# A change to a kernel

A Trainium2 kernel in raw Bass. Each change is traced through the code before it is run; then its result is given, and at the end why.

## The inputs

From the reference program:

~~~python
kernel_name = 'mk_flamingo_gated_d4_seqx_r8_6b99dd'
~~~

The reference program's inputs, by name, type and shape:

~~~text
x: float32 [8, 256, 128]
ctx_1024: float32 [8, 512, 128]
itok_BxS_8_8191: int32 [8, 256]
itok_BxS2_1_8191: int32 [8, 512]
mask_BxSxS2_if1: int32 [8, 256, 512]
mask_SxS2_bk0: bool [256, 512]
mask_BxS2_bk1: bool [8, 512]
g_xattn: float32 [4]
g_ffn: float32 [4]
L0_xattn_Wq: float32 [128, 128]
L0_xattn_bq: float32 [128]
L0_xattn_Wk: float32 [128, 128]
L0_xattn_bk: float32 [128]
L0_xattn_Wv: float32 [128, 128]
L0_xattn_bv: float32 [128]
L0_xattn_Wo: float32 [128, 128]
L0_xattn_bo: float32 [128]
L0_ffn_Wg: float32 [128, 8]
L0_ffn_W1: float32 [8, 128, 512]
L0_ffn_b1: float32 [8, 512]
L0_ffn_W2: float32 [8, 512, 128]
L0_ffn_b2: float32 [8, 128]
L1_xattn_w_query: float32 [128, 16, 64]
L1_xattn_b_query: float32 [16, 1, 64]
L1_xattn_w_value: float32 [128, 16, 64]
L1_xattn_b_value: float32 [16, 1, 64]
L1_xattn_w_key: float32 [128, 16, 64]
L1_xattn_b_key: float32 [16, 1, 64]
L1_xattn_w_projection: float32 [16, 128, 64]
L1_xattn_b_projection: float32 [1, 128]
L1_ffn_rhs: float32 [128, 128]
L2_xattn_W_q: float32 [128, 128]
L2_xattn_W_k: float32 [128, 128]
L2_xattn_W_v: float32 [128, 128]
L2_xattn_W_o: float32 [128, 128]
L2_ffn_router_W: float32 [128, 15]
L2_ffn_router_b: float32 [15]
L2_ffn_sW1: float32 [128, 128]
L2_ffn_sb1: float32 [128]
L2_ffn_sW2: float32 [128, 128]
L2_ffn_sb2: float32 [128]
L2_ffn_eW1: float32 [15, 128, 128]
L2_ffn_eb1: float32 [15, 128]
L2_ffn_eW2: float32 [15, 128, 128]
L2_ffn_eb2: float32 [15, 128]
L3_xattn_Wq: float32 [128, 128]
L3_xattn_bq: float32 [128]
L3_xattn_Wk: float32 [128, 128]
L3_xattn_bk: float32 [128]
L3_xattn_Wv: float32 [128, 128]
L3_xattn_bv: float32 [128]
L3_xattn_Wo: float32 [128, 128]
L3_xattn_bo: float32 [128]
L3_ffn_weight: float32 [128, 128]
L3_ffn_bias: float32 [128]
~~~

## The kernel

This version passes the check below. Parts that the changes do not touch are left out, as marked.

~~~python
from contextlib import ExitStack
import numpy as np
import concourse.bass as bass
from concourse import mybir
P = 128
B, S, S2, D = 8, 256, 512, 128
NTILE = B * S // P
QT = S // P
KT = S2 // P
CHUNK = 512
NCHUNK = B * S // CHUNK
HEADS = 16
# ... lines 13 to 55 left out
        res.qkv_in, res.ctx_in = ph.sem("qkv_in"), [ph.sem(f"ctx_in{i}") for i in range(CTX_LOADS)]
# ... lines 57 to 119 left out
def norm_phase(nc, io, res, name, transposed=True, router=None):
# ... lines 121 to 193 left out
def layer0_attention(nc, io, res):
    scale = 1.0 / float(np.sqrt(L0_E))
# ... lines 196 to 200 left out
def attend_layer0(nc, io, res, outer, O, scale):
# ... lines 202 to 206 left out
    rows = L0_GROUPS * L0_HEADS
# ... lines 208 to 210 left out
    with Phase(nc, "a0a") as ph:
        first = ph.sb("first", [P, NTILE, 6 * rows])
# ... lines 213 to 244 left out
        res.stores = [(s, 96) for s in k_stored] + [(s, 16) for s in wk_stored + wv_stored]
# ... lines 246 to 259 left out
        with ph.block() as block:
# ... lines 261 to 314 left out
            def _(pe):
# ... lines 316 to 339 left out
                def bias(out, at, n):
# ... lines 341 to 413 left out
            def _(act):
# ... lines 415 to 420 left out
                def cut(n, l, part, first):
# ... lines 422 to 510 left out
def project_out(nc, io, res, ph, O, wo_name, bo_name, gate, constants):
    wo = ph.sb("wo", [P, D])
# ... lines 513 to 517 left out
    stats_done, aggr_done, zeroed = ph.sem("stats_done"), ph.sem("aggr_done"), ph.sem("zeroed")
# ... lines 519 to 588 left out
    def __init__(self, ph, io, res, E, top_k, w_name, b_name, constants=None):
        self.constants = constants
        self.io, self.res, self.E, self.top_k, self.w_name, self.b_name = io, res, E, top_k, w_name, b_name
# ... lines 592 to 601 left out
        self.w_in, self.logits, self.biased, self.topped, self.shifted, self.exped, self.summed, self.inverted, self.normed = (
            ph.sem(n) for n in ("router_in", "logits", "biased", "topped", "shifted", "exped", "summed", "inverted", "normed"))
# ... lines 604 to 654 left out
    def __init__(self, ph, res, chunks, banks=None):
        self.res, self.chunks = res, chunks
# ... lines 657 to 704 left out
    first, pair, inv = ph.sb("first", [P, E]), ph.sb("pair", [P, NTILE]), ph.sb("inv", [P, NTILE])
# ... lines 706 to 825 left out
def queued_experts(nc, io, res, xn_dram, y_dram, weight, token, target):
# ... lines 827 to 830 left out
    with Phase(nc, "f0e") as ph:
# ... lines 832 to 842 left out
        banks = [ph.ps(f"psY{i}", [P, CHUNK]) for i in range(2)]
# ... lines 844 to 849 left out
        weighted, added, zeroed, stats_done, aggr_done = ph.sem("weighted"), ph.sem("added"), ph.sem("zeroed"), ph.sem("stats_done"), ph.sem("aggr_done")
        with ph.block() as block:
            @block.sync
            def _(sp):
# ... lines 854 to 867 left out
                for c in range(NCHUNK):
                    rows = y_dram[2 * c * CHUNK:2 * (c + 1) * CHUNK]
# ... lines 870 to 996 left out
def layer2_experts(nc, io, res):
# ... lines 998 to 1001 left out
    with Phase(nc, "f2") as outer:
# ... lines 1003 to 1005 left out
        with Phase(nc, "f2e") as ph:
# ... lines 1007 to 1019 left out
            with ph.block() as block:
                @block.tensor
                def _(pe):
                    def hide(n):
# ... lines 1024 to 1028 left out
                        pe.matmul(psH[n % H_RING][:], w1[:, e, :], res.xnT[:, c * CHUNK:(c + 1) * CHUNK], start=True, stop=True).then_inc(hidden, 1)
# ... lines 1030 to 1076 left out
                def _(act):
                    router.scalar(act)
                    act.wait_ge(weights_in[0], 64)
                    for n in range(N):
# ... lines 1081 to 1084 left out
                        act.activation(hT[n % A_RING][:], psH[n % H_RING][:], ACT.Relu, bias=b1[:, e:e + 1]).then_inc(acted, 1)
                        if c == 0 and TURN_AT + LEAD <= e < TURN_AT + LEAD + NCHUNK:
                            k = e - TURN_AT - LEAD
                            act.wait_ge(c_turned, k + 1)
                            act.copy(cT[:, 4 * k:4 * k + 4, :], psB[0:E]).then_inc(c_copied, 1)
# ... lines 1090 to 1145 left out
                def _(sp):
                    first.rows(sp)
HEAD_E = D // HEADS
PAIRS = HEADS // 2
COMBOS = ((0, 0), (0, 1), (0, 2), (1, 0), (1, 1), (2, 0))
HEAD_ROWS = len(COMBOS) * HEAD_E
GROUP_ROWS = 64
RUNS = ((0, 3), (3, 5), (5, 6))
N_COPIES = 6
RING = 3
V_COLS = 32
SLOT = HEAD_E + 1
QUAD = 4
QUADS = HEADS // QUAD
HALF = HEADS // 2
# ... lines 1161 to 1171 stand in the diff
    def __init__(self, nc, ph):
        self.k_op = [ph.sb(f"k_op{i}", [P, PAIRS, S2], BF16) for i in range(RING)]
        self.q_op = [ph.sb(f"q_op{i}", [P, PAIRS, S], BF16) for i in range(RING)]
        self.values = [ph.sb(f"values{i}", [P, KT, HEADS, V_COLS]) for i in range(RING)]
        self.wq, self.wv, self.wo = ([ph.sb(f"{n}{i}", [P, D]) for i in range(2)] for n in ("wq", "wv", "wo"))
        self.bq, self.bv, self.bo = ph.sb("bq", [P, 1]), ph.sb("bv", [P, 1]), ph.sb("bo", [1, D])
        self.bqs, self.madd_first = ph.sb("bqs", [P, 1]), ph.sb("madd_first", [P, QT, S2], BF16)
        self.y_first, self.first_rest, self.first_parts = ph.sb("y_first", [P, S]), ph.sb("first_rest", [P, S]), ph.sb("first_parts", [P, 3, S], BF16)
        self.pos_scr = nc.dram_tensor("pos_parts", [B, 3, S2], BF16).ap()
    def load_keys(self, sp, ks, u, r, sem):
        one = bass.ds(u, 1)
        for j in range(2):
            for first, end in RUNS:
                rows_j = slice(j * GROUP_ROWS + first * HEAD_E, j * GROUP_ROWS + end * HEAD_E)
                sp.dma_start(self.k_op[r][rows_j].rearrange("p t k -> p (t k)"),
                             ks[one, j, 0:end - first].rearrange("o c e t k -> (o c e) (t k)")).then_inc(sem, 16)
    def load_ones(self, eng, at, res, sem):
        for k_op in self.k_op:
            for j in range(2):
                rows_j = slice(j * GROUP_ROWS + at, j * GROUP_ROWS + at + 3)
                eng.dma_start(k_op[rows_j].rearrange("p t (n k) -> p (t n) k", k=P),
                              res.onesb[0:3, :].unsqueeze(1).to_broadcast([3, PAIRS * S2 // P, P])).then_inc(sem, 16)
    def load_positions(self, sp, u, r, sem):
# ... lines 1195 to 1200 stand in the diff
class FirstQueries:
    def __init__(self, ph, nb, res, cfg, bank):
        self.nb, self.res, self.cfg, self.bank = nb, res, cfg, bank
        self.made, self.biased, self.cut = (ph.sem(f"first_{n}") for n in ("made", "biased", "cut"))
        nb.first_rows = ph.sem("first_rows")
    def tensor(self, pe):
        pe.matmul(self.bank[:, 0:S], self.nb.wq[self.cfg.keys][:], self.res.xnT[:, 0:S], start=True, stop=True).then_inc(self.made, 1)
    def scalar(self, act):
        act.wait_ge(self.made, 1)
        act.activation(self.nb.y_first[:], self.bank[:, 0:S], ACT.Identity, bias=self.nb.bqs[:] if self.cfg.q_bias else 0.0,
                       scale=self.cfg.scale).then_inc(self.biased, 1)
    def split(self, eng):
        nb, cut = self.nb, self.cut
        p0, p1, p2 = (nb.first_parts[:, k, :] for k in range(3))
        eng.wait_ge(self.biased, 1)
        eng.tensor_copy(p0, nb.y_first[:]).then_inc(cut, 1)
        eng.wait_ge(cut, 1)
        eng.tensor_tensor(nb.first_rest[:], nb.y_first[:], p0, ALU.subtract).then_inc(cut, 1)
        eng.wait_ge(cut, 2)
        eng.tensor_copy(p1, nb.first_rest[:]).then_inc(cut, 1)
# ... lines 1221 to 1233 stand in the diff
        self.var, self.r0, self.rr, self.half, self.rstd, self.away = (
            ph.sb(f"tail_{n}", [P, NTILE]) for n in ("var", "r0", "rr", "half", "rstd", "away"))
        self.std, self.ready, self.rooted = ph.sb("tail_std", [P, NTILE]), ph.sem("tail_ready"), ph.sem("tail_rooted")
        self.newton, self.shifted, self.by_act, self.by_pool = (ph.sem(f"tail_{n}") for n in ("newton", "shifted", "by_act", "by_pool"))
        self.turned, self.copied = ph.sem("tail_turned"), ph.sem("tail_copied")
    def moments(self, dve, c):
        four = slice(4 * c, 4 * c + 4)
        dve.tensor_scalar(self.var[:, four], self.res.mv[:, four, 1], LN_EPS, None, ALU.add).then_inc(self.ready, 1)
        dve.tensor_scalar(self.away[:, four], self.res.mv[:, four, 0], -1.0, None, ALU.mult).then_inc(self.ready, 1)
    def vector(self, dve, c):
        newton, four = self.newton, slice(4 * c, 4 * c + 4)
        var, r0, rr, half, rstd = (a[:, four] for a in (self.var, self.r0, self.rr, self.half, self.rstd))
# ... lines 1246 to 1254 left out
        res = self.res
# ... lines 1256 to 1263 left out
    def scalar(self, act, c):
        res = self.res
        act.wait_ge(self.newton, 4 * c + 4)
        for t in (4 * c, 4 * c + 1):
            act.activation(res.xn[:, t, :], res.X[:, t, :], ACT.Identity, bias=self.away[:, t:t + 1]).then_inc(self.shifted, 1)
        for k in range(2):
            t = 4 * c + k
            act.wait_ge(self.shifted, 2 * c + k + 1)
            act.activation(res.xn[:, t, :], res.xn[:, t, :], ACT.Copy, scale=self.rstd[:, t:t + 1]).then_inc(self.by_act, 1)
# ... lines 1273 to 1278 left out
    def copy(self, act, c):
        act.wait_ge(self.turned, c + 1)
        act.copy(self.res.xnT[:, c * CHUNK:(c + 1) * CHUNK], self.psT[c % 2][:]).then_inc(self.copied, 1)
class NarrowConstants:
    def __init__(self, ph, nb, keys, res):
        self.nb, self.res, self.ones_in = nb, res, ph.sem("ones_in")
        self.slopes, self.slopes_b = ph.sb("slopes", [9, HEADS, S]), ph.sb("slopes_b", [9, HEADS, S], BF16)
# ... lines 1286 to 1291 left out
        self.keys, nb.first_keys = keys, ph.sem("first_keys")
    def sync(self, sp, io):
        nb = self.nb
        sp.dma_start(self.pos[:], io["key_pos"]).then_inc(self.const_in, 16)
        sp.dma_start(self.slopes[:], io["c_slopes"]).then_inc(self.const_in, 16)
# ... lines 1297 to 1302 left out
        sp.dma_start(nb.bq[:], io["L3_bq"].unsqueeze(1)).then_inc(self.weights_in, 16)
        sp.dma_start(nb.bv[:], io["L3_bv"].unsqueeze(1)).then_inc(self.weights_in, 16)
        sp.dma_start(nb.bo[:], io["L3_bo"].unsqueeze(0)).then_inc(self.weights_in, 16)
# ... lines 1306 to 1310 left out
        for r in range(RING):
            for j in range(2):
                at = j * GROUP_ROWS + HEAD_ROWS
                sp.dma_start(nb.q_op[r][at:at + 9], self.slopes_b[:, j * PAIRS:(j + 1) * PAIRS, :]).then_inc(self.placed, 16)
# ... lines 1315 to 1319 left out
    def gpsimd(self, pool):
        p0, p1, p2 = (self.pos_parts[:, k, :] for k in range(3))
        cut = self.pos_cut
        pool.wait_ge(self.const_in, 32)
        pool.tensor_copy(self.posf[:], self.pos[:]).then_inc(cut, 1)
        pool.wait_ge(cut, 1)
        pool.tensor_copy(p0, self.posf[:]).then_inc(cut, 1)
        pool.wait_ge(cut, 2)
        pool.tensor_tensor(self.posr[:], self.posf[:], p0, ALU.subtract).then_inc(cut, 1)
        pool.wait_ge(cut, 3)
        pool.tensor_copy(p1, self.posr[:]).then_inc(cut, 1)
        pool.wait_ge(cut, 4)
        pool.tensor_tensor(p2, self.posr[:], p1, ALU.subtract).then_inc(cut, 1)
# ... lines 1333 to 1336 left out
    def scalar(self, act):
        act.wait_ge(self.const_in, 32)
        act.copy(self.slopes_b[:], self.slopes[:]).then_inc(self.slopes_cut, 1)
class MaskConstants:
    def __init__(self, ph, nb, io, keys, res):
        self.nb, self.io, self.res, self.ones_in = nb, io, res, ph.sem("ones_in")
# ... lines 1343 to 1345 left out
        self.keys, nb.first_keys = keys, ph.sem("first_keys")
    def gpsimd(self, pool):
        nb, io = self.nb, self.io
        pool.tensor_scalar(nb.bqs[:], nb.bq[:], LayerThree.scale, None, ALU.mult).then_inc(self.bias_scaled, 1)
# ... lines 1350 to 1362 left out
        pool.tensor_tensor(nb.madd_first[:], nb.tri[:], nb.pad[:, 0:1, :].to_broadcast([P, QT, S2]), ALU.mult).then_inc(self.masked, 1)
# ... lines 1364 to 1367 left out
def narrow_attention(nc, io, res, cfg):
    rows = HEAD_ROWS + (9 if cfg.slopes else 0)
    with Phase(nc, cfg.name) as ph:
        ks = res.keys[cfg.keys]
        nb = res.narrow
        k_op, q_op, values, wq, wv, wo = nb.k_op, nb.q_op, nb.values, nb.wq[cfg.keys], nb.wv[cfg.keys], nb.wo[cfg.keys]
        bias_row, bias_tile = ph.sb("bias_row", [1, D]), ph.sb("bias_tile", [P, D])
        bias_spread, bias_tiled, bias_added = ph.sem("bias_spread"), ph.sem("bias_tiled"), ph.sem("bias_added")
# ... lines 1376 to 1388 left out
        T = ph.sb("T", [P, CHUNK])
# ... lines 1390 to 1401 left out
        psE = [ph.ps(f"psE{i}", [P, 2, 2, S]) for i in range(2)]
        psO = ph.ps("psO", [P, 2, S])
        psX = ph.ps("psX", [P, CHUNK])
# ... lines 1405 to 1408 left out
        biased, split_first, split = ph.sem("biased"), ph.sem("split_first"), ph.sem("split")
        q_stored = [ph.sem(f"q_stored{n}") for n in range(NCHUNK)]
        q_scr = nc.dram_tensor(f"{cfg.name}_queries", [B, N_COPIES, P, S], BF16).ap()
        query_made, bias_made, row_done = (ph.sem(n) for n in ("query_made", "bias_made", "row_done"))
# ... lines 1413 to 1422 left out
        back_turned, back_copied, projected, added = (ph.sem(n) for n in ("back_turned", "back_copied", "projected", "added"))
        last_in = ph.sem("last_in")
        pad_taken, pad_mixed = ph.sem("pad_taken"), ph.sem("pad_mixed")
# ... lines 1426 to 1431 stand in the diff
        M_SETS = 3
        def max_bank(s, j, first):
            i = s % M_SETS if first and s < LAG - 1 else 0
            return psM[j][:] if i == 0 else psE[i - 1][:, j].rearrange("p k q -> p (k q)")
        n_split = 4
        def store_queries(eng, n):
            some = slice(2 * n, 2 * n + 2) if n else slice(1, 2)
            for part in range(len(RUNS)):
                for c in range(*RUNS[part]):
                    eng.dma_start(q_scr[some, c].rearrange("b n q -> n b q"),
                                  y_parts[n][:, part, (0 if n else S):].rearrange("p (b q) -> p b q", q=S)).then_inc(q_stored[n], 16)
        def split_three(eng, whole, parts, rest, done, sem):
            eng.tensor_copy(parts[0], whole).then_inc(sem, 1)
            eng.wait_ge(sem, done + 1)
            eng.tensor_tensor(rest, whole, parts[0], ALU.subtract).then_inc(sem, 1)
            eng.wait_ge(sem, done + 2)
            eng.tensor_copy(parts[1], rest).then_inc(sem, 1)
            eng.wait_ge(sem, done + 3)
            eng.tensor_tensor(parts[2], rest, parts[1], ALU.subtract).then_inc(sem, 1)
# ... lines 1451 to 1456 left out
        with ph.block() as block:
            @block.sync
            def _(sp):
# ... lines 1460 to 1472 left out
                def load_queries(u):
                    sp.wait_ge(q_stored[u // 2], 16 * N_COPIES)
                    for j in range(2):
                        at = j * GROUP_ROWS
                        sp.dma_start(q_op[u % RING][at:at + HEAD_ROWS].rearrange("p t q -> p (t q)"),
                                     q_scr[u, :, at:at + GROUP_ROWS].rearrange("c (e t) q -> c e (t q)", e=HEAD_E)).then_inc(loaded[u % RING], 16)
                def cross_masks(u):
                    sp.wait_ge(masked_T, u + 1)
                    for j in range(2):
                        sp.dma_start(maddT_cross[u % RING][(1 - j) * GROUP_ROWS:(2 - j) * GROUP_ROWS],
                                     maddT[u % RING][j * GROUP_ROWS:(j + 1) * GROUP_ROWS]).then_inc(crossed[u % RING], 16)
                def maxima(v, half):
                    sp.wait_ge(max_negated, 2 * v + half + 1)
                    n = HALF // 2
                    for j in range(2):
# ... lines 1488 to 1493 stand in the diff
                sp.wait_ge(split_first, 4)
                store_queries(sp, 0)
                load_queries(1)
                cross_masks(0)
                for v in range(B):
                    if 1 <= v < B - 1:
                        if v >= 2:
                            sp.wait_ge(exped, (v - 1) * HEADS)
# ... lines 1502 to 1515 left out
                    if v + 1 < NCHUNK:
                        sp.wait_ge(split, 4 * (v + 1))
# ... lines 1518 to 1526 left out
            def _(pool):
                def own_masks(u):
# ... lines 1529 to 1531 left out
                    if u >= RING:
                        pool.wait_ge(max_read, (u - RING + 1) * HEADS * QT)
                    if cfg.slopes:
                        pool.tensor_scalar(madd[r][:], mask_i[r][:], 0.0, -BIG, ALU.is_equal, ALU.mult).then_inc(masked, 1)
                    else:
                        pool.tensor_tensor(madd[r][:], tri[:], pad[:, u:u + 1, :].to_broadcast([P, QT, S2]), ALU.mult).then_inc(pad_mixed, 1)
                        pool.wait_ge(pad_mixed, u)
                        pool.tensor_scalar(madd[r][:], madd[r][:], BIG, None, ALU.subtract).then_inc(masked, 1)
                def turned_masks(u):
                    r = u % RING
                    if u >= RING:
                        pool.wait_ge(exped, (u - RING + 1) * HEADS)
# ... lines 1544 to 1552 left out
                def split_queries(n):
                    pool.wait_ge(biased, n + 1)
                    if n > 1:
                        pool.wait_ge(split, 4 * (n - 1))
                    split_three(pool, y[n][:], [y_parts[n][:, k, :] for k in range(3)], y_rest[:], 4 * (n - 1), split)
                def split_max(v, half):
                    done = (2 * v + half) * n_split
                    pool.wait_ge(max_read, (v * HEADS + (half + 1) * HALF) * QT)
# ... lines 1561 to 1567 left out
                def normalise(u):
                    pool.wait_ge(rec_done, u + 1)
                    turned = T[:].rearrange("p (n j m) -> p n j m", n=4, j=4)
                    for s in range(2):
                        pool.tensor_tensor(A[:].rearrange("p t (g s j c) -> p (t g) s j c", g=2, s=2, j=4)[:, :, s],
                                           turned[:, :, :, s * SLOT:s * SLOT + HEAD_E],
                                           rec[:, :, :, s:s + 1].to_broadcast([P, 4, 4, HEAD_E]), ALU.mult).then_inc(normed, 1)
                def bias_batch(u):
                    if u == 0:
                        pool.wait_ge(bias_tiled, 1)
                    for t in range(u * QT, (u + 1) * QT):
                        pool.tensor_tensor(res.X[:, t, :], res.X[:, t, :], bias_tile[:], ALU.add).then_inc(bias_added, 1)
                pool.wait_ge(biased, 1)
# ... lines 1581 to 1583 left out
                split_queries(1)
                for v in range(B):
                    split_max(v, 0)
                    if v == 0:
                        own_masks(1)
                    if v + 1 < B:
# ... lines 1590 to 1614 stand in the diff
                def turn_out(u):
                    pe.wait_ge(out_read, u + 1)
                    for t in range(QT):
                        for g in range(2):
                            n = t * 2 + g
                            last = pe.transpose(psX[:, n * P:(n + 1) * P], OT[:, g, t * P:(t + 1) * P], res.ident[:])
                    last.then_inc(out_turned, 1)
                def turn_back(u):
                    pe.wait_ge(normed, 2 * u + 2)
                    for t in range(QT):
                        last = pe.transpose(psX[:, t * P:(t + 1) * P], A[:, t, :], res.ident[:])
                    last.then_inc(back_turned, 1)
                def project(u):
                    pe.wait_ge(back_copied, u + 1)
                    for t in range(QT):
                        for j in range(QUAD):
                            rows_j = slice(j * V_COLS, (j + 1) * V_COLS)
                            last = pe.matmul(psX[rows_j, t * P:(t + 1) * P], AT[:, t * P + j * V_COLS:t * P + (j + 1) * V_COLS], wo[:],
                                             start=True, stop=True, tile_position=(0, j * V_COLS), skip_group_check=True)
                    last.then_inc(projected, 1)
                def maximum(v, r, s, j, first):
# ... lines 1636 to 1643 stand in the diff
                        last = pe.matmul(max_bank(s, j, first)[c * n:(c + 1) * n, :], q_op[r][group, s // 2, s % 2 * P + c * n:s % 2 * P + (c + 1) * n],
# ... lines 1645 to 1652 stand in the diff
                        end = min(at + V_COLS, 3 * HALF * QT)
                        last = pe.matmul(psX[at:end, 0:P], cut[:, at:end], res.identb[:],
                                         start=True, stop=True, tile_position=(0, at), skip_group_check=True)
                    last.then_inc(max_turned, 1)
                def score_waits(w, s, first):
# ... lines 1658 to 1661 left out
                    if not (first and s < 2):
                        pe.wait_ge(exped, w * HEADS + s - 1)
                def score_half(r, s, j):
                    n = GROUP_ROWS
                    group = slice(j * n, j * n + rows + 3)
                    for k in range(2):
                        at = (s % 2 * 2 + k) * P
                        for c in range(2):
                            pe.matmul(psE[s % 2][c * n:(c + 1) * n, j, k, :], k_op[r][group, s // 2, at + c * n:at + (c + 1) * n], q_op[r][group, s // 2, :],
# ... lines 1671 to 1679 left out
                def weigh(w, r, quad, t, first):
                    if t == 0:
                        pe.wait_ge(exped, w * HEADS + (quad + 1) * QUAD)
# ... lines 1683 to 1692 left out
                def step(v, r, turn, inner=False):
                    take_max, after_first, finish = inner or v < B, inner or v >= 1, inner or v >= 2
                    if take_max:
                        if not inner and v == 0:
                            pe.wait_ge(nb.first_keys, 2 * 16 * n_keys)
                            pe.wait_ge(nb.first_rows, 16 * n_first)
# ... lines 1699 to 1702 left out
                    for s in range(HEADS if take_max else LAG):
# ... lines 1704 to 1708 left out
                        if take_exp:
                            if es == 0:
                                pe.wait_ge(crossed[at], 32 * (w // RING + 1))
                            score_waits(w, es, first)
                            score_half(at, es, 0)
                            mask_half(at, es, 0)
                            score_half(at, es, 1)
# ... lines 1716 to 1723 stand in the diff
                        if quad >= 0 and take_exp:
                            weigh(w, at, quad, t, first)
                        if quad < 0 and (inner or w >= 1):
                            weigh(w - 1, (at - 1) % RING, QUADS - 1, t, False)
# ... lines 1728 to 1737 left out
                        if take_max:
                            if s == MAX_SLOTS[0]:
                                if finish:
                                    pe.wait_ge(added, v - 1)
                                elif v >= 1:
                                    pe.wait_ge(max_negated, 2 * v)
                                turn_maxima(v, r, 0)
                            if s == V_SLOT:
                                pe.wait_ge(max_negated, 2 * v + 1)
                                pe.wait_ge(context_in[r], 16 * (turn + 1))
                                for t in range(KT):
                                    for j in range(QUAD):
                                        rows_j, at = slice(j * V_COLS, (j + 1) * V_COLS), t * P + j * V_COLS
                                        last = pe.matmul(psX[rows_j, t * P:(t + 1) * P], cT[r][:, at:at + V_COLS], wv[:],
                                                         start=True, stop=True, tile_position=(0, j * V_COLS), skip_group_check=True)
                                last.then_inc(v_made, 1)
                steps(step)
                for t in range(KT):
                    weigh(B - 1, (B - 1) % RING, QUADS - 1, t, False)
                pe.wait_ge(added, B - 1)
                turn_out(B - 1)
                turn_back(B - 1)
# ... lines 1760 to 1781 stand in the diff
                    act.copy(OT[:], psO[:]).then_inc(out_read, 1)
                def copy_turned(u):
                    act.wait_ge(out_turned, u + 1)
                    act.copy(T[:], psX[:]).then_inc(turned_out, 1)
                def negate(v, half, again):
# ... lines 1787 to 1789 left out
                    act.activation(max_parts[half][:], psX[0:3 * HALF * QT, 0:P], ACT.Copy, scale=-1.0).then_inc(max_negated, 1)
                def copy_back(u):
                    act.wait_ge(back_turned, u + 1)
                    act.copy(AT[:], psX[:, 0:S]).then_inc(back_copied, 1)
                def copy_values(v, r):
                    act.wait_ge(v_made, v + 1)
                    for s in range(2):
                        act.copy(values[r][:].rearrange("p k (g s j) m -> p (k g) s j m", g=2, s=2)[:, :, s, :, s * SLOT:s * SLOT + HEAD_E],
                                 psX[:].rearrange("p (n s j c) -> p n s j c", s=2, j=4, c=HEAD_E)[:, :, s]).then_inc(v_out, 1)
                def step(v, r, turn, inner=False):
                    take_max, after_first, finish = inner or v < B, inner or v >= 1, inner or v >= 2
                    for s in range(HEADS if take_max else LAG):
                        w, _, es = scored_now(v, r, s)
                        if after_first or s >= LAG:
                            act.wait_ge(scored, w * HEADS + es + 1)
                            if inner or w > 0 or es >= 2 * QUAD:
                                act.wait_ge(weighted, w * QUADS + es // QUAD - 1)
                            head, k = es // 2 * 2 % (2 * QUAD), es % 2 * 2
                            act.activation(probs[:, head:head + 2, k:k + 2, :], psE[es % 2][:], ACT.Exp).then_inc(exped, 1)
# ... lines 1809 to 1828 left out
            def _(dve):
                def invert(u):
                    dve.wait_ge(turned_out, u + 1)
                    sums = T[:].rearrange("p (n j m) -> p n j m", n=4, j=4)[:, :, :, HEAD_E:2 * SLOT:SLOT]
                    dve.tensor_scalar(den[:], sums, cfg.sink, None, ALU.add).then_inc(den_done, 1)
                    dve.wait_ge(den_done, u + 1)
                    dve.reciprocal(rec[:], den[:]).then_inc(rec_done, 1)
                def add(u):
# ... lines 1837 to 1840 left out
                    dve.scalar_tensor_tensor(x, psX[:, 0:S], res.gates[:, cfg.gate:cfg.gate + 1], x, ALU.mult, ALU.add).then_inc(added, 1)
                def maximum(v, r, s, first):
                    t = s % 2
                    for j in (1, 0):
                        h = s // 2 * 2 + j
                        dve.wait_ge(max_scored, v * HEADS * QT + QT * s + 2 - j)
# ... lines 1847 to 1851 left out
                def step(v, r, turn, inner=False):
# ... lines 1853 to 1855 left out
                    for s in range(HEADS if take_max else LAG):
# ... lines 1857 to 1864 left out
                        if cfg.q_bias and not inner and v == 0 and s == 0:
                            dve.wait_ge(bias_made, 1)
                            dve.tensor_tensor(bias_row[:], psX[0:1, 0:D], nb.bo[:], ALU.add).then_inc(row_done, 1)
# ... lines 1868 to 1881 left out
WIDE_E = 64
WIDE_V = HEADS * WIDE_E
W_PAIRS = HEADS // 2
VC = WIDE_V // CHUNK
def layer1_attention(nc, io, res):
    scale = 1.0 / float(np.sqrt(WIDE_E))
# ... lines 1888 to 1890 left out
    with Phase(nc, "a1") as ph:
        wq, q_bias, wo, bias_row = res.wq1, res.q_bias, res.wo1, res.bias_row1
# ... lines 1893 to 1895 left out
        values = [ph.sb(f"values{i}", [P, KT, WIDE_V]) for i in range(2)]
# ... lines 1897 to 1907 left out
        psE = [ph.ps(f"psE{i}", [P, 2, 2, S]) for i in range(halves)]
        psO = ph.ps("psO", [P, 2, S])
        psX = ph.ps("psX", [P, CHUNK])
# ... lines 1911 to 1913 left out
        zeroed, q_made, q_cast = ph.sem("zeroed"), ph.sem("q_made"), ph.sem("q_cast")
# ... lines 1915 to 1934 left out
        def load(eng, dst, src, b, sem):
            rows = src[bass.ds(b, 1)].rearrange("o p a k -> (o p) (a k)")
            eng.dma_start(dst[:].rearrange("p a k -> p (a k)"), rows).then_inc(sem, 16)
# ... lines 1938 to 1943 left out
        with ph.block() as block:
# ... lines 1945 to 2009 left out
            def _(pe):
                def query(v, p):
                    for j in range(2):
                        at = p * P + j * WIDE_E
                        last = pe.matmul(psQ[j * WIDE_E:(j + 1) * WIDE_E, :], wq[:, at:at + WIDE_E], res.xnT[:, bass.ds(v * S, S)],
                                         start=True, stop=True, tile_position=(0, j * WIDE_E), skip_group_check=True)
                    last.then_inc(q_made, 1)
# ... lines 2017 to 2119 left out
            def _(act):
                def query(v, r, p):
                    act.wait_ge(q_made, v * W_PAIRS + p + 1)
                    act.activation(qT[r][:, p, :], psQ, ACT.Identity, bias=q_bias[:, p:p + 1], scale=scale)
                    act.activation(qb[r][:, p, :], psQ, ACT.Identity, bias=q_bias[:, p:p + 1], scale=scale).then_inc(q_cast, 1)
                def cast_keys(v, p, first):
# ... lines 2126 to 2128 left out
                    act.copy(kb[p % K_RING][:], k_part[p % K_RING][:]).then_inc(part_cast, 1)
                def read_out(w, p, first):
# ... lines 2131 to 2134 left out
                    act.copy(o_raw[p % 2][:], psO[:]).then_inc(o_read, 1)
                def step(v, r, turn, inner=False):
# ... lines 2137 to 2144 left out
                    for p in range(W_PAIRS):
                        if take_exp:
                            n = (v - 1) * W_PAIRS + p
                            for half in range(halves):
                                act.wait_ge(scored, 4 * n + 2 * half + 2)
                                act.activation(probs[p % 2][:, :, 2 * half:2 * half + 2, :], psE[half][:], ACT.Exp).then_inc(exped, 1)
# ... lines 2151 to 2163 left out
            def _(dve):
# ... lines 2165 to 2173 left out
                def add(u):
                    dve.wait_ge(projected, u + 1)
                    x = res.X[:, bass.ds(u * QT, QT), :].rearrange("p t d -> p (t d)")
                    dve.scalar_tensor_tensor(x, psY, res.gates[:, 1:2], x, ALU.mult, ALU.add).then_inc(added, 1)
# ... lines 2178 to 2221 left out
        self.res = res
        self.var, self.std, self.r0, self.rr, self.half, self.rstd = (
            ph.sb(f"span_{n}", [P, NTILE]) for n in ("var", "std", "r0", "rr", "half", "rstd"))
# ... lines 2225 to 2230 left out
        res, newton, spread = self.res, self.newton, self.spread
# ... lines 2232 to 2249 left out
def layer1_int8(nc, io, res):
    with Phase(nc, "q1") as ph:
# ... lines 2252 to 2256 left out
        wq = ph.sb("wq", [P, D])
# ... lines 2258 to 2267 left out
        first = FirstQueries(ph, res.narrow, res, LayerTwo, ph.ps("psQ", [P, CHUNK]))
# ... lines 2269 to 2271 left out
        by_dve = ph.sem("by_dve")
        stats_done, aggr_done = ph.sem("stats_done"), ph.sem("aggr_done")
        with ph.block() as block:
            @block.sync
# ... lines 2276 to 2288 stand in the diff
                def weights():
                    dve.wait_ge(w_in, 16)
                    dve.tensor_reduce(w_max[:], wT[:], AX.X, ALU.max, apply_absolute_value=True).then_inc(w_step, 1)
                    dve.wait_ge(w_step, 1)
# ... lines 2293 to 2326 left out
                dve.tensor_scalar(x_gate[:], x_scale[:], res.gates[:, 5:6], None, ALU.mult).then_inc(step, 1)
# ... lines 2328 to 2336 left out
                dve.tensor_tensor(wq[:], psW[:, 0:D], col_scale[:], ALU.mult).then_inc(w_copied, 1)
# ... lines 2338 to 2344 left out
                add(3)
                norm.vector(dve, 2)
                norm.vector(dve, 3)
                dve.wait_ge(norm.newton, 4 * NCHUNK)
# ... lines 2349 to 2355 stand in the diff
                    pe.wait_ge(rounded, c + 1)
                    if c >= 2:
                        pe.wait_ge(copied, c - 1)
                    for k in range(4):
                        last = pe.transpose(psT[c % 2][:, k * P:(k + 1) * P], xr[:, 4 * c + k, :], res.ident[:])
                    last.then_inc(turned, 1)
                def product(c):
# ... lines 2363 to 2365 left out
                    for k in range(4):
                        t = 4 * c + k
                        last = pe.matmul(psY[c % 2][:, k, :], xq[:, t * P:(t + 1) * P], wq[:], start=True, stop=True)
# ... lines 2369 to 2372 left out
                pe.matmul(psW[:, D:2 * D], res.ones[:], diag[:], start=True, stop=True).then_inc(w_turned, 1)
# ... lines 2374 to 2392 left out
            def _(act):
                def rounding(c):
                    four = xr[:, 4 * c:4 * c + 4, :]
                    act.wait_ge(clipped, c + 1)
                    act.activation(four, four, ACT.Identity, bias=rounder[:, 0:1]).then_inc(rounded, 1)
                def integers(c):
                    act.wait_ge(turned, c + 1)
                    act.activation(xq[:, c * CHUNK:(c + 1) * CHUNK], psT[c % 2][:], ACT.Identity, bias=rounder[:, 1:2]).then_inc(copied, 1)
# ... lines 2401 to 2424 left out
def layer3_ternary(nc, io, res):
    with Phase(nc, "q3") as ph:
        span = TokenSpan(ph, res)
        w, bias = res.w3, res.bias3
# ... lines 2429 to 2431 left out
        wq = ph.sb("wq", [P, D], BF16)
# ... lines 2433 to 2447 left out
        with ph.block() as block:
# ... lines 2449 to 2456 left out
            def _(dve):
# ... lines 2458 to 2462 left out
                dve.tensor_scalar(bias[:], bias[:], res.gates[:, 7:8], None, ALU.mult).then_inc(bias_gated, 1)
# ... lines 2464 to 2473 left out
                dve.tensor_tensor(wq[:], over[:], under[:], ALU.subtract).then_inc(ternary, 1)
# ... lines 2475 to 2478 left out
                dve.scalar_tensor_tensor(out_scale[:], w_mean[:], res.gates[:, 7:8], x_scale[:], ALU.mult, ALU.mult).then_inc(step, 1)
# ... lines 2480 to 2492 left out
                for c in range(2):
                    x = res.X[:, 4 * c:4 * c + 4, :]
                    dve.tensor_tensor(x, x, bias[:].unsqueeze(1).to_broadcast([P, 4, D]), ALU.add).then_inc(bias_added, 1)
# ... lines 2496 to 2505 left out
            def _(pool):
                pool.wait_ge(bias_gated, 1)
                pool.wait_ge(clipped, NCHUNK)
                for c in range(2, NCHUNK):
                    x = res.X[:, 4 * c:4 * c + 4, :]
                    pool.tensor_tensor(x, x, bias[:].unsqueeze(1).to_broadcast([P, 4, D]), ALU.add).then_inc(bias_pool, 1)
# ... lines 2512 to 2560 left out
def more_layouts(a, io):
    split = lambda w: w.reshape(w.shape[0], D // L0_E, L0_E).transpose(0, 2, 1)
# ... lines 2563 to 2591 left out
    for part in range(3):
# ... lines 2593 to 2601 left out
def build(nc, io):
    res = Resident()
    with Phase(nc, "res") as ph:
        res.X = ph.sb("X", [P, NTILE, D])
        res.xn = ph.sb("xn", [P, NTILE, D])
        res.xnT = ph.sb("xnT", [P, NTILE * P])
        res.stats, res.mv = ph.sb("stats", [P, NTILE, 6]), ph.sb("mv", [P, NTILE, 2])
        res.gates = ph.sb("gates", [P, 8])
        res.w3, res.bias3 = ph.sb("w3", [P, D]), ph.sb("bias3", [P, D])
        res.top, res.low, res.root = ph.sb("top", [P, NTILE]), ph.sb("low", [P, NTILE]), ph.sb("root", [P, 1])
        res.ident = ph.sb("ident", [P, P])
        res.identb = ph.sb("identb", [P, P], BF16)
        res.ones = ph.sb("ones", [P, P])
        res.onesb = ph.sb("onesb", [P, P], BF16)
        with Phase(nc, "ahead") as pa:
            res.wq1 = pa.sb("wq1", [P, WIDE_V])
            res.q_bias = pa.sb("q_bias", [P, W_PAIRS])
            res.wo1 = pa.sb("wo1", [P, W_PAIRS, D])
            res.bias_row1 = pa.sb("bias_row1", [1, D])
            res.keys = [nc.dram_tensor(f"keys{i}", [B, 2, 3, HEAD_E, PAIRS, S2], BF16).ap() for i in (2, 3)]
# ... lines 2622 to 2624 left out
            res.y_dram = nc.dram_tensor("f0_y", [2 * NTILE * P + L0_EXPERTS * L0_CAPACITY, D], F32).ap()
# ... lines 2626 to 2681 left out
~~~

## The check

Each version is built for the chip and then run in the instruction-level simulator with its race detector on. The run must end, and the outputs must be finite and agree with the reference within bounds. A version can fail by a data race, a semaphore race, a deadlock, NaN or inf, wrong values, a read of memory that it has not written, or a refusal by the build. The simulator fills memory that was never written with NaN and refuses most reads of bytes that still belong to an earlier tile.

## Change 1, to the kernel above

~~~diff
--- before.py
+++ after.py
@@ -1161,11 +1161,11 @@
 class LayerTwo:
     name, weights, keys, q_bias = "a2", "L2", 0, False
     scale = 1.0 / float(np.sqrt(HEAD_E))
-    gate, sink, slopes = 2, 1.0, True
+    gate, sink, slopes, late_rows = 2, 1.0, True, True
 class LayerThree:
     name, weights, keys, q_bias = "a3", "L3", 1, True
     scale = float(D) ** -0.5
-    gate, sink, slopes = 3, 0.0, False
+    gate, sink, slopes, late_rows = 3, 0.0, False, False
 def max_place(h, t):
     return (h // HALF * HALF + h % 2 * (HALF // 2) + h % HALF // 2) * QT + t
 class NarrowBuffers:
@@ -1195,6 +1195,10 @@
         for j, a in ((j, a) for j in range(2) for a in range(3)):
             at = j * GROUP_ROWS + HEAD_ROWS + 3 * a
             sp.dma_start(self.k_op[r][at:at + 3], self.pos_scr[bass.ds(u, 1)].rearrange("o c k -> (o c) k").unsqueeze(1).to_broadcast([3, PAIRS, S2])).then_inc(sem, 16)
+    def load_first(self, eng, j, part):
+        for c in range(*RUNS[part]):
+            at = j * GROUP_ROWS + c * HEAD_E
+            eng.dma_start(self.q_op[0][at:at + HEAD_E], self.first_parts[j * GROUP_ROWS:(j + 1) * GROUP_ROWS, part, :]).then_inc(self.first_rows, 16)
     def add_masks(self, ph):
         self.tri, self.triT = ph.sb("tri", [P, QT, S2], BF16), ph.sb("triT", [P, KT, S], BF16)
         self.padT, self.pad = ph.sb("padT", [P, B, KT]), ph.sb("pad", [P, B, S2], BF16)
@@ -1221,13 +1225,10 @@
         eng.wait_ge(cut, 3)
         eng.tensor_tensor(p2, nb.first_rest[:], p1, ALU.subtract).then_inc(cut, 1)
     def rows(self, eng):
-        nb = self.nb
         for part, ready in enumerate((1, 3, 4)):
             eng.wait_ge(self.cut, ready)
             for j in range(2):
-                for c in range(*RUNS[part]):
-                    at = j * GROUP_ROWS + c * HEAD_E
-                    eng.dma_start(nb.q_op[0][at:at + HEAD_E], nb.first_parts[j * GROUP_ROWS:(j + 1) * GROUP_ROWS, part, :]).then_inc(nb.first_rows, 16)
+                self.nb.load_first(eng, j, part)
 class NormTail:
     def __init__(self, ph, res, psT):
         self.res, self.psT = res, psT
@@ -1426,6 +1427,7 @@
         zeroed, sums_set = ph.sem("zeroed"), ph.sem("sums_set")
         LAG = 13
         MAX_SLOTS, READ_SLOT, OUT_SLOT, INVERT_SLOT, BACK_SLOT, PROJECT_SLOT, V_SLOT = (8, 0), 0, 2, 3, 5, 7, 11
+        QUERY_SLOTS = (1, 3, 5, 7)
         def scored_now(v, r, s):
             return (v - 1, (r - 1) % RING, s + HEADS - LAG) if s < LAG else (v, r, s - LAG)
         STATS_SLOT = LAG - B + 1
@@ -1488,6 +1490,9 @@
                         at = j * GROUP_ROWS + rows
                         sp.dma_start(q_op[v % RING][at:at + 3, half * n:(half + 1) * n, :].rearrange("c h q -> c (h q)"),
                                      max_parts[half][j * 3 * HALF:(j + 1) * 3 * HALF, :]).then_inc(max_in[half], 16)
+                if cfg.late_rows:
+                    for part in range(len(RUNS)):
+                        nb.load_first(sp, 0, part)
                 load_maskT(0)
                 load_context(0)
                 load_mask(1)
@@ -1590,25 +1595,27 @@
                         turned_masks(v + 1)
                     if cfg.q_bias:
                         bias_batch(v)
+                    if v == 1:
+                        split_queries(NCHUNK - 1)
                     split_max(v, 1)
                     if v >= 1:
                         normalise(v - 1)
                     if v + 2 < B:
                         own_masks(v + 2)
-                    if v + 2 < NCHUNK:
-                        split_queries(v + 2)
+                    if v == 0:
+                        split_queries(2)
                 normalise(B - 1)
             @block.tensor
             def _(pe):
-                def queries():
-                    banks = [psE[0][:, 1, 0], psE[1][:, 0], psE[1][:, 1], psO]
-                    for n, bank in enumerate(banks):
-                        if n == 0:
-                            pe.matmul(bank, wq[:], res.xnT[:, S:2 * S], start=True, stop=True).then_inc(query_made, 1)
-                        else:
-                            pe.matmul(bank[:].rearrange("p k q -> p (k q)"), wq[:], res.xnT[:, n * CHUNK:(n + 1) * CHUNK], start=True, stop=True).then_inc(query_made, 1)
-                        if n == 0 and cfg.q_bias:
-                            pe.matmul(psX[0:1, 0:D], nb.bv[:], wo[:], start=True, stop=True).then_inc(bias_made, 1)
+                def query(n):
+                    if n >= 1:
+                        pe.wait_ge(biased, n)
+                        if cfg.q_bias:
+                            pe.wait_ge(bias_tiled, 1)
+                    at = n * CHUNK if n else S
+                    pe.matmul(psX[:, 0 if n else S:], wq[:], res.xnT[:, at:(n + 1) * CHUNK], start=True, stop=True).then_inc(query_made, 1)
+                def make_bias():
+                    pe.matmul(psX[0:1, 0:D], nb.bv[:], wo[:], start=True, stop=True).then_inc(bias_made, 1)
                 def spread_bias():
                     pe.wait_ge(row_done, 1)
                     pe.matmul(psX[:, 0:D], res.ones[0:1, :], bias_row[:], start=True, stop=True).then_inc(bias_spread, 1)
@@ -1636,8 +1643,6 @@
                     back = M_SETS if first and s < LAG else 1
                     if not (first and s < M_SETS):
                         pe.wait_ge(max_read, v * HEADS * QT + QT * (s - back) + 2 - j)
-                    elif s == 1 and j == 1:
-                        pe.wait_ge(biased, NCHUNK)
                     group = slice(j * GROUP_ROWS, j * GROUP_ROWS + rows)
                     n = GROUP_ROWS
                     for c in range(2):
@@ -1645,8 +1650,8 @@
                                          k_op[r][group, s // 2, :], start=True, stop=True, tile_position=(j * n, c * n))
                     last.then_inc(max_scored, 1)
                 def turn_maxima(v, r, half):
-                    if cfg.q_bias and r == 0 and half == 0:
-                        pe.wait_ge(bias_tiled, 1)
+                    if r == 0 and half == 0:
+                        pe.wait_ge(biased, NCHUNK)
                     pe.wait_ge(max_split, (2 * v + half + 1) * n_split)
                     cut = max_cut[half][:].rearrange("p j c m -> p (j c m)")
                     for at in range(0, 3 * HALF * QT, V_COLS):
@@ -1716,8 +1721,10 @@
                             mask_half(at, es, 1).then_inc(scored, 1)
                         if take_max:
                             maximum(v, r, s, 0, not inner and v == 0)
-                        if not inner and v == 0 and s == 0:
-                            queries()
+                        if cfg.q_bias and not inner and v == 0 and s == 0:
+                            make_bias()
+                        if not inner and v == 0 and s in QUERY_SLOTS:
+                            query(QUERY_SLOTS.index(s))
                         if cfg.q_bias and not inner and v == 0 and s == 2:
                             spread_bias()
                         quad, t = es // QUAD - 1, es % QUAD
@@ -1760,22 +1767,28 @@
                 project(B - 1)
             @block.scalar
             def _(act):
-                froms = [psE[0][:, 1, 0]] + [a.rearrange("p k q -> p (k q)") for a in (psE[1][:, 0], psE[1][:, 1], psO[:])]
-                tos = [y[0][:, S:2 * S]] + [y[n][:] for n in range(1, NCHUNK)]
+                def take_query(n):
+                    act.wait_ge(query_made, n + 1)
+                    half = slice(0 if n else S, CHUNK)
+                    act.activation(y[n][:, half], psX[:, half], ACT.Identity, bias=nb.bqs[:] if cfg.q_bias else 0.0, scale=cfg.scale).then_inc(biased, 1)
+                def clear_values(r):
+                    act.activation(values[r][:].rearrange("p k h m -> p (k h m)").rearrange("p (n d) -> p n d", d=P),
+                                   res.ones[:].unsqueeze(1).to_broadcast([P, KT * HEADS * V_COLS // P, P]), ACT.Copy, scale=0.0).then_inc(zeroed, 1)
+                    act.wait_ge(zeroed, r + 1)
+                    for s in range(2):
+                        sums = values[r][:].rearrange("p k (g s j) m -> p (k g) s j m", g=2, s=2)[:, :, s, :, s * SLOT + HEAD_E]
+                        act.copy(sums, res.ones[:, 0:2 * KT * QUAD].rearrange("p (n j) -> p n j", j=QUAD)).then_inc(sums_set, 1)
+                if cfg.late_rows:
+                    for part in range(len(RUNS)):
+                        nb.load_first(act, 1, part)
                 for n in range(NCHUNK):
-                    act.wait_ge(query_made, n + 1)
-                    act.activation(tos[n], froms[n], ACT.Identity, bias=nb.bqs[:] if cfg.q_bias else 0.0, scale=cfg.scale).then_inc(biased, 1)
-                if cfg.q_bias:
-                    act.wait_ge(bias_spread, 1)
-                    act.activation(bias_tile[:], psX[:, 0:D], ACT.Copy, scale=res.gates[:, cfg.gate:cfg.gate + 1]).then_inc(bias_tiled, 1)
+                    take_query(n)
+                    if n == 0 and cfg.q_bias:
+                        act.wait_ge(bias_spread, 1)
+                        act.activation(bias_tile[:], psX[:, 0:D], ACT.Copy, scale=res.gates[:, cfg.gate:cfg.gate + 1]).then_inc(bias_tiled, 1)
+                    if n < RING and cfg.slopes:
+                        clear_values(n)
                 if cfg.slopes:
-                    for r in range(RING):
-                        act.activation(values[r][:].rearrange("p k h m -> p (k h m)").rearrange("p (n d) -> p n d", d=P),
-                                       res.ones[:].unsqueeze(1).to_broadcast([P, KT * HEADS * V_COLS // P, P]), ACT.Copy, scale=0.0).then_inc(zeroed, 1)
-                        act.wait_ge(zeroed, r + 1)
-                        for s in range(2):
-                            sums = values[r][:].rearrange("p k (g s j) m -> p (k g) s j m", g=2, s=2)[:, :, s, :, s * SLOT + HEAD_E]
-                            act.copy(sums, res.ones[:, 0:2 * KT * QUAD].rearrange("p (n j) -> p n j", j=QUAD)).then_inc(sums_set, 1)
                     act.wait_ge(sums_set, 2 * RING)
                 def read_out(u):
                     act.wait_ge(weighted, (u + 1) * QUADS)
@@ -2276,13 +2289,11 @@
             def _(sp):
                 sp.dma_start(wT[:], io["L1_rhsT"]).then_inc(w_in, 16)
                 ahead.sync(sp, io)
-                first.rows(sp)
             @block.gpsimd
             def _(pool):
                 ahead.gpsimd(pool)
                 for c in range(NCHUNK - 1):
                     norm.gpsimd(pool, c)
-                first.split(pool)
                 ahead.finish(pool)
             @block.vector
             def _(dve):
@@ -2349,7 +2360,9 @@
                 for t in range(NTILE - 4, NTILE):
                     dve.tensor_scalar(res.xn[:, t, :], res.X[:, t, :], res.mv[:, t, 0:1], norm.rstd[:, t:t + 1],
                                       ALU.subtract, ALU.mult).then_inc(by_dve, 1)
+                first.split(dve)
                 dve.wait_ge(by_dve, 4)
+                dve.wait_ge(first.cut, 4)
             @block.tensor
             def _(pe):
                 def turn(c):
~~~

### Trace

1. The hunks in order.
- `late_rows` is True for LayerTwo and False for LayerThree. `load_first` issues, for one `j` and one `part`, the copies from `first_parts` into `q_op[0]`, each adding 16 to `first_rows`. `rows` now calls it.
- `QUERY_SLOTS = (1, 3, 5, 7)` is new.
- In the attention phase, the sync queue issues `load_first(sp, 0, part)` and the scalar queue `load_first(act, 1, part)`, for a2 only.
- Pool moves `split_queries(3)` to v = 1 before `split_max(v, 1)`, and keeps `split_queries(2)` at v = 0.
- TensorE: `queries()` into psE and psO becomes `query(n)` into psX. `make_bias` is separated. The `biased` wait in `maximum` goes, and `turn_maxima` waits `biased >= NCHUNK` instead of `bias_tiled`.
- ScalarE: `take_query(n)` reads psX, with the bias tile and `clear_values` interleaved.
- q1: `first.rows(sp)` is dropped, and `first.split` moves from Pool to VectorE with a closing wait on `first.cut`.

2. Do the first rows still arrive in full? RUNS (0,3), (3,5), (5,6) give 3+2+1 = 6 copies per `j`, so 12 copies and 192 increments, as the old loop made. For a2, six come from sync and six from scalar. TensorE still has `pe.wait_ge(nb.first_rows, 16 * n_first)`; `n_first` is left out, but the total is unchanged. The destination rows are `at:at + HEAD_E`, 0–47 and 64–111, apart from the slope and maxima rows. The semaphore was already waited on from a2 while made in q1, so its use across the phases is not new. For a3, `first.rows(sp)` remains in f2.

3. Are `first_parts` complete before a2 copies them? `first.split(dve)` waits `biased >= 1`, then steps `cut` 1, 2, 3, 4, each read preceded by its wait. `dve.wait_ge(first.cut, 4)` holds VectorE in q1 until the last part is written. All operands are SBUF tiles of 128 partitions starting at 0, legal on VectorE. No printed Pool or sync line in q1 still needs `cut`. The copies in a2 come after that block.

4. Trace of the query loop in a2 (no bias). Slot 1: `query(0)` writes `psX[:, S:]`, columns 256–511, from `xnT[:, 256:512]`. The conditional in the slice covers the start only, so n = 1 writes columns 0–511 from 512:1024. Slot 3 waits `biased >= 1`, slot 5 waits 2, slot 7 waits 3. Slot 8 is `MAX_SLOTS[0]`, where `turn_maxima(0, 0, 0)` waits `biased >= 4`. ScalarE reads psX in `take_query(n)` after `query_made >= n + 1`. Each overwrite therefore follows the read of the previous one. In a2, psX is ordered as a whole bank.

5. Could this wait in a circle? Pool begins with `biased >= 1`, then `split_queries(1)` needs `biased >= 2`, met by slot 3. It then reaches `split_max(0, 0)` on 16 maxima, slots 0–7, which TensorE issues without needing Pool. TensorE's slot 8 needs `max_split >= 4`, which that call gives. ScalarE clears `values[n]` between takes, needing only its own `zeroed`. No cycle is seen.

6. Are the later query stores ordered? Sync waits `split >= 4 * (v + 1)`: 4, 8, 12 for v = 0, 1, 2. Pool makes chunk 1 at the start, chunk 2 at the end of v = 0 and chunk 3 during v = 1. `y_rest` is guarded by `split >= 4 * (n - 1)`, 4 and then 8. The counts fit.

7. The removed wait in `maximum`, `elif s == 1 and j == 1: pe.wait_ge(biased, NCHUNK)`, guarded psE[0] bank j = 1, which held query 0. Queries no longer touch psE or psO, so nothing there needs it. The removed `bias_tiled` wait is covered in `query(n >= 1)`.

8. Trace of a3 (`q_bias` True). Slot 0: `make_bias` writes `psX[0:1, 0:D]`, adding `bias_made`. VectorE then waits `bias_made >= 1` and runs `dve.tensor_tensor(bias_row[:], psX[0:1, 0:D], ...)`, adding `row_done`. Slot 1: `query(0)` writes `psX[:, 256:512]` across all 128 partitions. Its guards sit under `if n >= 1`, so it has none. Is there a wait on `row_done` or on VectorE before it? `maximum` at s = 1 with first True waits only when `not (first and s < M_SETS)`, and M_SETS is 3, so s = 0, 1, 2 take no `max_read`. Nothing printed orders `query(0)` after the VectorE read. The columns are disjoint, 0–127 against 256–511, but psX is [128, 512] fp32, one 2 KiB bank, and partition 0 lies in quadrant 0 for both.

9. Slot 2 has the same shape. `spread_bias` waits `row_done >= 1` and writes `psX[:, 0:D]`. ScalarE meanwhile runs `take_query(0)`, reading `psX[:, 256:512]` once `query_made` is 1. `spread_bias` has no wait on `biased`. `row_done` comes from VectorE and says nothing of ScalarE, so a TensorE write and a ScalarE read of one bank are unordered. The Trainium skill's PSUM page says any two engines on one bank and quadrant collide even at disjoint columns, and that guarding must go by bank. In the earlier version query 0 was in psE[0], so in these first slots psX saw only bias work.

10. Do the accesses really come close? VectorE has the maxima of slot 0 to reduce, two whole banks, and whether they precede the bias read is in omitted lines. TensorE puts only four 512-column matmuls between `make_bias` and `query(0)`. Overlap is plausible for the VectorE read, less so for ScalarE's. The values themselves would stay right where no overlap occurs, the bytes being disjoint.

11. Weighing: rows, splits, counts and order in a2 and q1 hold. The one fault seen is in a3, where psX is shared by bank but guarded by column. Met first is `query(0)` against the VectorE read of the bias row, then `spread_bias` against `take_query(0)`. The forecast is a reported bank conflict. The doubt is whether the detector compares banks without a wait between, or only bytes or actual overlap.

Verdict before the run: it fails with a data race (chance of passing: 42 in 100).

### Result

The version failed with a data race.

~~~text
PsumBankConflict: PSUM bank conflict (core 0): DVE READ(a3_psX) and the earlier PE WRITE(a3_psX) both use PSUM bank 7, partitions 0-31, and nothing orders them: the earlier instruction is PE instruction #6069 and engine DVE is only synchronized with PE instructions through #6064.
Prior Instruction I-15633 :  PE Matmult out=[dt.float32@a3_psX_set+256:[[512, 128], [1, 256]]] in=[dt.float32@res_xnT_set+256:[[2048, 128], [1, 256]], dt.float32@narrow_wq1_set:[[128, 128], [1, 128]]] start_tensor_calc=True stop_tensor_calc=True tile_size=(128, 128) tile_position=(0, 0)  update:S[a3_query_made]++1
Current Instruction I-19514 : DVE TensorTensor wait:S[a3_bias_made]>=1 out=[dt.float32@a3_bias_row_set:[[128, 1], [1, 128]]] in=[dt.float32@a3_psX_set:[[512, 1], [1, 128]], dt.float32@narrow_bo_set:[[128, 1], [1, 128]]] op=AluOpType.add  update:S[a3_row_done]++1
~~~

## Trying a fix

Step 8 found this: PE #6069 (I-15633) is `query(0)` writing a3_psX at +256, I-19514 the VectorE bias read, synchronized only through #6064, both in bank 7, partitions 0-31. This repair supplies a `row_done` wait, and a `biased` wait for step 9's twin slip.

~~~diff
--- before.py
+++ after.py
@@ -1613,4 +1613,6 @@
                         if cfg.q_bias:
                             pe.wait_ge(bias_tiled, 1)
+                    elif cfg.q_bias:
+                        pe.wait_ge(row_done, 1)
                     at = n * CHUNK if n else S
                     pe.matmul(psX[:, 0 if n else S:], wq[:], res.xnT[:, at:(n + 1) * CHUNK], start=True, stop=True).then_inc(query_made, 1)
@@ -1618,4 +1620,5 @@
                     pe.matmul(psX[0:1, 0:D], nb.bv[:], wo[:], start=True, stop=True).then_inc(bias_made, 1)
                 def spread_bias():
+                    pe.wait_ge(biased, 1)
                     pe.wait_ge(row_done, 1)
                     pe.matmul(psX[:, 0:D], res.ones[0:1, :], bias_row[:], start=True, stop=True).then_inc(bias_spread, 1)
~~~

TensorE now writes query 0 only after VectorE has read the bias row, and the bias tile only after ScalarE has read query 0; `query(1)` already waits for `bias_tiled`. Neither wait closes a circle in printed code: `row_done` needs `make_bias` from slot 0, `biased` needs `query(0)`. Later increments of `biased` follow the counted one on ScalarE. The remaining risk is a left-out VectorE wait or a fault further on in a3 that this one hid. Chance of passing: 87 in 100.

The patched version passed the check.

The run confirms that with both waits a3 passes in the simulator; the patched version was not run on a chip. The patch cures the fault by ordering TensorE after the two reads. It gives up `query(0)` running beside VectorE's bias read and `spread_bias` beside `take_query(0)`. The wait in `spread_bias` was not tested alone, and its old `row_done` wait is now redundant. What VectorE does before its bias read stands in left-out lines, so that the new `row_done` wait closes no circle rests on the run, which ended.

## Why change 1 failed

The deciding rule, from the check's message and the Trainium skill's PSUM page, is that accesses of two engines must be ordered by bank and quadrant, not by address. Before the change, `queries()` put query 0 in `psE[0][:, 1, 0]`, so in these first slots psX held bias work alone.

By that page a chip raises `PSUM_COLLISION` and can return wrong data if the two accesses overlap in time. Whether they would overlap was not run.

The trace in hindsight. Step 8 decided it and holds. Step 10 left VectorE's order to omitted lines, but its count of four matmuls between `make_bias` and `query(0)` fits the message's two PE instruction numbers if `make_bias` is #6064.

The result settles step 11's doubt: the check reports a shared bank and partitions where nothing orders the accesses, though the bytes are disjoint. Step 9's second fault was not reached by the message. The patched version does not have it, since `spread_bias` now waits `biased`, but no run showed that fault by itself.

To carry over. When a change moves matmul output into a PSUM bank that already serves other work, list every engine access to that bank and find what orders each pair on different engines that shares a 32-partition quadrant, disjoint columns included. Check first the trip that a guard such as `if n >= 1` skips.
